# A change to a kernel

A Trainium2 kernel in Tile for eight cores. Each change is traced through the code before it is run; then its result is given, and at the end why.

## The inputs

From the reference program:

~~~python
kernel_name = 'mk_macaron_d1_jaxref_r4_6ec191'
_drawn_inputs = setup_float32
def setup_float32(seed: int=0):
    np.random.seed(seed)
    _w = jnp.asarray
    def _L0_attn_setup():
        import jax, jax.numpy as jnp
        import numpy as np
        import math
        D_MODEL = 256
        NUM_HEADS = 16
        HEAD_DIM = D_MODEL // NUM_HEADS
        key = jax.random.key(0)
        k_x, k_qkv, k_o = jax.random.split(key, 3)
        B, S = (2, 512)
        x = jax.random.normal(k_x, (B, S, D_MODEL), dtype=jnp.float32)
        sigma_qkv = math.sqrt(2.0 / (D_MODEL + 3 * D_MODEL))
        w_qkv = jax.random.truncated_normal(k_qkv, -3.0, 3.0, (3 * D_MODEL, D_MODEL), dtype=jnp.float32) * sigma_qkv
        sigma_o = math.sqrt(2.0 / (D_MODEL + D_MODEL))
        w_out = jax.random.truncated_normal(k_o, -3.0, 3.0, (D_MODEL, D_MODEL), dtype=jnp.float32) * sigma_o
        return {'x': x, 'w_qkv': w_qkv, 'w_out': w_out}
    _L0_attn_in = _L0_attn_setup()
    def _L0_ffn_setup():
        import jax, jax.numpy as jnp
        import numpy as np
        K = 2
        key = jax.random.key(0)
        ks = jax.random.split(key, 9)
        B, S, D, O, E = (4, 256, 256, 256, 8)
        sc = 0.02
        return {'x': jax.random.normal(ks[0], (B, S, D), dtype=jnp.float32), 'gate_w': jax.random.normal(ks[1], (D, E), dtype=jnp.float32) * sc, 'gate_b': jax.random.normal(ks[2], (E,), dtype=jnp.float32) * sc, 'w1': jax.random.normal(ks[3], (E, D, O), dtype=jnp.float32) * sc, 'b1': jax.random.normal(ks[4], (E, O), dtype=jnp.float32) * sc, 'w2': jax.random.normal(ks[5], (E, O, O), dtype=jnp.float32) * sc, 'b2': jax.random.normal(ks[6], (E, O), dtype=jnp.float32) * sc, 'w3': jax.random.normal(ks[7], (E, O, O), dtype=jnp.float32) * sc, 'b3': jax.random.normal(ks[8], (E, O), dtype=jnp.float32) * sc}
    _L0_ffn_in = _L0_ffn_setup()
    _d = {'L0_attn_x': _L0_attn_in['x'], 'L0_attn_w_qkv': _L0_attn_in['w_qkv'], 'L0_attn_w_out': _L0_attn_in['w_out'], 'L0_ffn_gate_w': _L0_ffn_in['gate_w'], 'L0_ffn_gate_b': _L0_ffn_in['gate_b'], 'L0_ffn_w1': _L0_ffn_in['w1'], 'L0_ffn_b1': _L0_ffn_in['b1'], 'L0_ffn_w2': _L0_ffn_in['w2'], 'L0_ffn_b2': _L0_ffn_in['b2'], 'L0_ffn_w3': _L0_ffn_in['w3'], 'L0_ffn_b3': _L0_ffn_in['b3']}
    _x0 = _d['L0_attn_x']
    _d['L0_attn_x'] = jax.random.normal(jax.random.fold_in(jax.random.key(0), 1), (1, 4096, 256), dtype=_x0.dtype)
    del _x0
    return _d
def setup_float32(seed=0):
    import zlib
    import numpy as np
    out = dict(_drawn_inputs(seed))
    spreads = {}
    factors = {'L0_ffn_gate_w': 8.0,
     'L0_ffn_gate_b': 8.0,
     'L0_ffn_w1': 8.0,
     'L0_ffn_b1': 8.0,
     'L0_ffn_w2': 8.0,
     'L0_ffn_b2': 8.0,
     'L0_ffn_w3': 8.0,
     'L0_ffn_b3': 8.0}
    for name, (base, spread) in spreads.items():
        noise = np.random.default_rng([zlib.crc32(name.encode()), seed]).standard_normal(out[name].shape)
        drawn = base * np.exp(spread * noise) if base else spread * noise
        out[name] = jnp.asarray(drawn.astype(out[name].dtype))
    for name, factor in factors.items():
        out[name] = (out[name] * factor).astype(out[name].dtype)
    return out
def setup_inputs():
    return {k: jnp.asarray(v).astype(jnp.bfloat16) for k, v in setup_float32(0).items()}
~~~

## The kernel

This version passes the check below. Parts that the changes do not touch are left out, as marked.

~~~python
from concourse import mybir
import concourse.bass as bass
BF = mybir.dt.bfloat16
F = mybir.dt.float32
U32 = mybir.dt.uint32
ACT = mybir.ActivationFunctionType
ALU = mybir.AluOpType
AX = mybir.AxisListType
ENG = mybir.EngineType
G = [list(range(8))]
EPS = 1e-5
THR = 3.5
MS = {ENG.PE, ENG.Activation, ENG.DVE}
def input_shard_spec():
    return {}
def kernel(tc, ins, outs):
    nc = tc.nc
    out = outs[0]
    ins = {n: t[tuple([slice(None)] * len(t.shape))] for n, t in ins.items()}
    x = ins["L0_attn_x"]
    wq, wo = ins["L0_attn_w_qkv"], ins["L0_attn_w_out"]
    def exchange(*items):
        with tc.collective(replica_groups=G, shared_outs=[d for d, _, _, _ in items], sems=len(items)) as cc:
            incs = [cc.remote_dma_broadcast_einops(d, s, remote_sem=sem, **{mode: pat}) for (d, s, mode, pat), sem in zip(items, cc.sems)]
            for (d, _, _, _), sem, inc in zip(items, cc.sems, incs):
                cc.wait_inc(sem, inc, acquire=[d])
    with tc.sbuf_pool(name="const", bufs=1) as cp, tc.sbuf_pool(name="work", bufs=2) as wp, \
            tc.psum_pool(name="psL", bufs=3) as pL, tc.psum_pool(name="psO", bufs=1) as pO, tc.psum_pool(name="psM", bufs=1) as pM:
        def L(shape, dt=F):
# ... lines 30 to 35 stand in the diff
        nc.scalar.dma_start(out=xb[:], in_=xv[:, bass.ds(pid, 1), :, :].rearrange("p r c d -> p (r c) d"))
        w = cp.tile([128, 8, 3, 2, 256], BF, name="w")
        bnat = cp.tile([8, 3, 256], BF, name="bnat")
        gwb = cp.tile([128, 2, 8], BF, name="gwb")
        b3bc = cp.tile([128, 8, 256], BF, name="b3bc")
        gbb = cp.tile([8, 1], BF, name="gbb")
        for i in range(3):
            nc.sync.dma_start(out=bnat[:, i, :], in_=ins["L0_ffn_b%d" % (i + 1)])
        wqn = cp.tile([128, 6, 256], BF, name="wqn")
        won = cp.tile([128, 2, 256], BF, name="won")
        for e in range(8):
            if e == 4:
                nc.sync.dma_start(out=wqn[:], in_=wq.rearrange("(m p) i -> p m i", p=128))
                nc.sync.dma_start(out=won[:], in_=wo.rearrange("(m p) i -> p m i", p=128))
            for i in range(3):
                nc.sync.dma_start(out=w[:, e, i, :, :], in_=ins["L0_ffn_w%d" % (i + 1)][e].rearrange("(k p) o -> p k o", p=128))
                if e == 0 and i == 0:
                    nc.sync.dma_start(out=gwb[:], in_=ins["L0_ffn_gate_w"].rearrange("(k p) e -> p k e", p=128))
                    nc.sync.dma_start(out=gbb[:], in_=ins["L0_ffn_gate_b"].unsqueeze(1))
            if e == 2:
                b3f = ins["L0_ffn_b3"].rearrange("e o -> (e o)").unsqueeze(0).to_broadcast([128, 2048])
                nc.sync.dma_start(out=b3bc[:].rearrange("p e o -> p (e o)"), in_=b3f)
# ... lines 58 to 60 left out
        ident = cp.tile([128, 128], BF, name="ident")
# ... lines 62 to 64 left out
        zeros = cp.tile([128, 384], BF, name="zeros")
# ... lines 66 to 68 left out
        nc.vector.memset(zeros[:], 0.0)
        nc.vector.memset(ones8f[:], 1.0)
        nc.vector.memset(mhalf[:], -0.5)
        nc.vector.tensor_copy(out=ident[:], in_=identf[:])
# ... lines 73 to 80 left out
        gbf = cp.tile([8, 1], F, name="gbf")
        bT = cp.tile([128, 3, 2, 8], F, name="bT")
        x1 = cp.tile([128, 4, 256], F, name="x1")
        x2 = cp.tile([128, 4, 256], F, name="x2")
        x2b = cp.tile([128, 4, 256], BF, name="x2b")
        hTb = cp.tile([128, 2, 512], BF, name="hTb")
        hTl = cp.tile([128, 2, 512], BF, name="hTl")
# ... lines 88 to 90 left out
        x2all = cp.tile([128, 4, 8, 256], BF, name="x2all")
# ... lines 92 to 94 left out
        QK, V = [], []
        for c in range(4):
            QK.append(cp.tile([128, 2, 8, 128], BF, name="QK%d" % c))
            V.append(cp.tile([128, 8, 48], BF, name="V%d" % c))
# ... lines 99 to 102 left out
        at = [cp.tile([128, 8, 32], BF, name="at%d" % c) for c in range(4)]
        stat1 = cp.tile([8, 1, 2], F, name="stat1")
        stat2 = cp.tile([8, 4, 2], F, name="stat2")
        safe = cp.tile([1, 1], mybir.dt.int32, name="safe")
        h32 = cp.tile([128, 4, 256], F, name="h32")
        def act_copy(o, i):
            nc.scalar.activation(out=o, in_=i, func=ACT.Copy)
        def dve_copy(o, i):
            nc.vector.tensor_copy(out=o, in_=i)
        def warm(k):
            p = M([128, 384])
            for _ in range(k):
                nc.tensor.matmul(p[:], lhsT=zeros[:, :128], rhs=zeros[:], start=True, stop=True)
        def ln_mv(srcs):
            n = len(srcs)
            st = wp.tile([128, 4, 6], F, name="st", bufs=4)
            mv = wp.tile([128, 4, 2], F, name="mv", bufs=4)
            for t in range(n):
                nc.vector.bn_stats(out=st[:, t, :], in_=srcs[t])
            for t in range(n):
                nc.vector.bn_aggr(out=mv[:, t, :], in_=st[:, t, :])
            return mv
        def ln_rs(mv, n, on_pool):
            rs = wp.tile([128, 4], F, name="rs", bufs=4)
            if on_pool:
                nc.gpsimd.tensor_scalar(out=rs[:, :n], in0=mv[:, :n, 1], scalar1=EPS, scalar2=None, op0=ALU.add)
                nc.gpsimd.tensor_tensor(out=rs[:, :n], in0=rs[:, :n], in1=mhalf[:, :n], op=ALU.pow)
            else:
                lv = wp.tile([128, 4], F, name="lv", bufs=4)
                nc.scalar.activation(out=lv[:, :n], in_=mv[:, :n, 1], func=ACT.Ln, bias=epst[:])
                nc.scalar.activation(out=rs[:, :n], in_=lv[:, :n], func=ACT.Exp, scale=-0.5)
# ... lines 134 to 183 stand in the diff
            for hh in (hTb, hTl):
                for k in range(2):
                    nc.tensor.matmul(p[:8, :n], lhsT=gwb[:, k, :], rhs=hh[:, k, c0 : c0 + n], start=i == 0, stop=i == 3)
                    i += 1
            nc.vector.tensor_scalar(out=lT[:, c0 : c0 + n], in0=p[:8, :n], scalar1=gbf[:], scalar2=None, op0=ALU.add)
        def gate2(ps, t0, nt):
            p = ps([128, 4, 8])
            for t in range(nt):
                nc.tensor.transpose(p[:, t, :], lT[:, (t0 + t) * 128 : (t0 + t + 1) * 128], identf[:8, :8])
            dve_copy(lt[:, t0 : t0 + nt, :], p[:, :nt, :])
        def stats(stat, c0, n):
            nm = wp.tile([8, 1], F, name="nm")
            ex = wp.tile([8, 512], F, name="ex", bufs=1)
            nc.vector.reduce_max(out=stat[:, 0:1], in_=lT[:, c0 : c0 + n], axis=AX.X)
# ... lines 198 to 204 stand in the diff
            av = allst[:].rearrange("p r (c f) -> p (r c) f", f=2)
            mz = wp.tile([8, 2], F, name="mz")
            nmg = wp.tile([8, 1], F, name="nmg")
            ew = wp.tile([8, 8 * ns], F, name="ew")
            nc.vector.reduce_max(out=mz[:, 0:1], in_=av[:, :, 0], axis=AX.X)
            nc.vector.tensor_scalar(out=nmg[:], in0=mz[:, 0:1], scalar1=-1.0, scalar2=None, op0=ALU.mult)
            nc.scalar.activation(out=ew[:], in_=av[:, :, 0], func=ACT.Exp, bias=nmg[:])
            yield
            es = wp.tile([8, 8 * ns], F, name="es")
            zs = wp.tile([8, 1], F, name="zs")
            nc.vector.tensor_tensor(out=es[:], in0=ew[:], in1=av[:, :, 1], op=ALU.mult)
            nc.vector.reduce_sum(out=zs[:], in_=es[:], axis=AX.X)
            nc.vector.reciprocal(out=mz[:, 1:2], in_=zs[:])
            dg = wp.tile([8, 2, 8], F, name="dg")
            nc.vector.tensor_tensor(out=dg[:], in0=identf[:8, :8].unsqueeze(1).to_broadcast([8, 2, 8]), in1=mz[:].unsqueeze(2).to_broadcast([8, 2, 8]), op=ALU.mult)
            yield
            p = ps([128, 2, 8])
            nc.tensor.matmul(p[:].rearrange("p a b -> p (a b)"), lhsT=ones8f[:], rhs=dg[:].rearrange("p a b -> p (a b)"), start=True, stop=True)
            a = wp.tile([128, 4, 8], F, name="a")
            nc.vector.tensor_tensor(out=a[:], in0=lt[:], in1=p[:, 0, :].unsqueeze(1).to_broadcast([128, 4, 8]), op=ALU.subtract)
            bcs = wp.tile([128, 8], F, name="bcs")
            dve_copy(bcs[:], p[:, 1, :])
            pr = wp.tile([128, 4, 8], F, name="pr")
            nc.scalar.activation(out=pr[:], in_=a[:], func=ACT.Exp)
            yield
            nc.vector.tensor_tensor(out=pr[:], in0=pr[:], in1=bcs[:].unsqueeze(1).to_broadcast([128, 4, 8]), op=ALU.mult)
            t8 = wp.tile([128, 4, 8], F, name="t8")
            for t in range(4):
                nc.vector.max(out=t8[:, t, :], in_=pr[:, t, :])
            ind = wp.tile([128, 4, 8], F, name="ind")
            nc.vector.tensor_tensor(out=ind[:], in0=pr[:], in1=t8[:, :, 1:2].to_broadcast([128, 4, 8]), op=ALU.is_ge)
# ... lines 236 to 242 stand in the diff
            act_copy(indT[:], p[:])
            box["indT"] = indT
            wt = wp.tile([128, 4, 8], F, name="wt")
            nc.vector.scalar_tensor_tensor(out=wt[:], in0=pr[:], scalar=-1.0, in1=ind[:], op0=ALU.mult, op1=ALU.mult)
            whl = wp.tile([128, 4, 8, 2], BF, name="whl", bufs=1)
            nc.vector.tensor_copy(out=whl[:, :, :, 0], in_=wt[:])
            nc.vector.tensor_tensor(out=whl[:, :, :, 1], in0=wt[:], in1=whl[:, :, :, 0], op=ALU.subtract)
            box["whl"] = whl
            yield
            p = ps([128, 8, 2])
            for t in range(4):
                nc.tensor.matmul(p[:].rearrange("p a b -> p (a b)"), lhsT=ones[:], rhs=whl[:, t].rearrange("p a b -> p (a b)"), start=t == 0, stop=t == 3)
            wsb = wp.tile([128, 8], F, name="wsb")
            nc.vector.tensor_reduce(out=wsb[:], in_=p[:], axis=AX.X, op=ALU.add)
            corr = wp.tile([128, 2, 8], F, name="corr")
# ... lines 258 to 308 stand in the diff
            for hh in range(2):
# ... lines 310 to 345 stand in the diff
            dve_copy(fs[:].rearrange("p a b -> p (a b)"), p[:])
            ok = wp.tile([128, 2], F, name="ok", bufs=1)
# ... lines 348 to 362 stand in the diff
            yield
            hb = wp.tile([128, 256], BF, name="hb", bufs=4)
            ln_apply(hb[:], px[:, c, :], mv, rs, 0)
            yield
            p = ps([128, 2, 128], BF)
            for k in range(2):
                nc.tensor.transpose(p[:, k, :], hb[:, k * 128 : (k + 1) * 128], ident[:])
            hT = wp.tile([128, 2, 128], BF, name="hT")
            dve_copy(hT[:], p[:])
            yield
            p = ps([128, 2, 2, 128])
            for hh in range(2):
# ... lines 375 to 381 stand in the diff
            yield
# ... lines 383 to 389 stand in the diff
        def qk(u, Ps):
            j, T = u
            off = max(0, T - 4 * j)
            lg = L([128, 2, 512])
            wd = 512 - off * 128
            for hh in range(2):
                b = 64 * hh
# ... lines 397 to 405 stand in the diff
            if T == 4 * j:
                ovs[j] = pO.tile([128, 4, 2, 48], F, name="ov")
                nc.tensor.matmul(ovs[j][:].rearrange("p a b c -> p (a b c)"), lhsT=zeros[:, :128], rhs=zeros[:], start=True, stop=False, skip_group_check=True)
            P = Ps.pop(u)
            for qt in range(off, 4):
                for hh in range(2):
                    nc.tensor.matmul(ovs[j][:, qt, hh, :], lhsT=P[:, hh, (qt - off) * 128 : (qt - off + 1) * 128], rhs=V[T // 8][:, T % 8, :], start=False, stop=last, skip_group_check=True)
            if last:
                r = wp.tile([128, 4, 2], F, name="r")
                ov = ovs.pop(j)
                nc.vector.reciprocal(out=r[:], in_=ov[:, :, :, 32])
                for hh in range(2):
                    nc.vector.tensor_tensor(out=Os[j // 2][:, 4 * (j % 2) : 4 * (j % 2) + 4, 16 * hh : 16 * hh + 16], in0=ov[:, :, hh, 16 * hh : 16 * hh + 16], in1=r[:, :, hh : hh + 1].to_broadcast([128, 4, 16]), op=ALU.mult)
        def attend(js, background, finished):
            units = [(j, T) for j in js for T in list(range(4 * j, 4 * j + 4)) + list(range(0, 4 * j))]
            Ps, ovs = {}, {}
            n = len(units)
# ... lines 423 to 437 stand in the diff
            p = ps([128, 2, 128], BF)
            av = at[c][:].rearrange("p r f -> p (r f)")
            for k in range(2):
                nc.tensor.transpose(p[:, k, :], av[:, k * 128 : (k + 1) * 128], ident[:])
            atT = wp.tile([128, 2, 128], BF, name="atT")
            dve_copy(atT[:], p[:])
            yield
            p = ps([128, 256])
            for k in range(2):
                nc.tensor.matmul(p[:], lhsT=atT[:, k, :], rhs=woT[:, k, :], start=k == 0, stop=k == 1)
            nc.vector.tensor_tensor(out=x2[:, c, :], in0=p[:], in1=x1[:, c, :], op=ALU.add)
            mv = ln_mv([x2[:, c, :]])
            rs = ln_rs(mv, 1, not fast)
            yield
            if not fast:
                yield
            h3 = wp.tile([128, 256], F, name="h3")
            ln_apply(h3[:], x2[:, c, :], mv, rs, 0)
            yield
            tr_hl(ps, h3, c, fast)
            if fast:
                act_copy(x2b[:, c, :], x2[:, c, :])
            else:
                nc.gpsimd.tensor_copy(out=x2b[:, c, :], in_=x2[:, c, :])
                exchange((x2all[:, c], x2b[:, c, :], "repeat", "R p f -> S p R f"))
            yield
            gate1(ps, c * 128, 128)
            yield
            gate2(ps, c, 1)
            stats(stat2[:, c], c * 128, 128)
            yield
# ... lines 469 to 527 stand in the diff
                for gidx in range(T // 4 + 1):
                    p = L([128, 2, 512])
                    for hh in range(2):
                        b = 64 * hh
                        nc.tensor.matmul(p[:, hh, :], lhsT=QK[T // 8][b : b + 16, 0, T % 8, :], rhs=QK[gidx // 2][b : b + 16, 1, 4 * (gidx % 2) : 4 * (gidx % 2) + 4, :], start=True, stop=True)
                    wd = min(512, (T - 4 * gidx + 1) * 128)
                    src = p[:, :, :wd]
                    if gidx == T // 4:
                        sc = wp.tile([128, 2, 512], F, name="sc", bufs=1)
                        act_copy(sc[:, :, :wd], src)
                        nc.gpsimd.affine_select(out=sc[:, :, wd - 128 : wd], in_=sc[:, :, wd - 128 : wd], pattern=[[0, 2], [-1, 128]], compare_op=ALU.is_ge, fill=-3.0e38, base=0, channel_multiplier=1)
                        src = sc[:, :, :wd]
                    nc.vector.reduce_max(out=mx[:, :, gidx], in_=src, axis=AX.X)
                m1 = wp.tile([128, 2], F, name="m1")
                nc.vector.reduce_max(out=m1[:], in_=mx[:, :, : T // 4 + 1], axis=AX.X)
                nc.vector.tensor_scalar(out=neg[:, :, T], in0=m1[:], scalar1=-1.0, scalar2=None, op0=ALU.mult)
            for hh in range(2):
                p = M([128, 128], BF)
                nc.tensor.transpose(p[:32, :], neg[:, hh, :], ident[:])
                nt = wp.tile([32, 128], BF, name="nt")
# ... lines 548 to 587 stand in the diff
~~~

## The check

Each version is built for the chip and then run in the instruction-level simulator with its race detector on. The run must end, and the outputs must be finite and agree with the reference within bounds. A version can fail by a data race, a semaphore race, a deadlock, NaN or inf, wrong values, a read of memory that it has not written, or a refusal by the build. The simulator fills memory that was never written with NaN and refuses most reads of bytes that still belong to an earlier tile. Tile gives a tile its slot at its first write; tiles of one tag take their slots in the order in which the code first writes them, while other ready work may be reordered; a deadlock over slots is found when the kernel is built. The race detector takes semaphore waits and drains, with what follows from them, as order. Queue order serves between TensorE's matmuls and transposes, except in the row-tile case below; on another engine it does not order a compute instruction's write after an earlier compute instruction's read, whatever the distance. It also counts as data races, when nothing orders them, two engines on one PSUM bank and 32-partition quadrant, reads included; two matmuls from different row tiles of one tiling mode into one bank and quadrant; and two Pool instructions in which different Q7 cores both read or both write the same 16 partitions, the cores being counted from each operand's start partition. A wait on an engine's compute instruction covers its earlier compute instructions. Most reads of SBUF or PSUM bytes last written under another tensor's name are refused, padding included.

## Change 1, to the kernel above

~~~diff
--- before.py
+++ after.py
@@ -30,6 +30,11 @@
             return pL.tile(shape, dt, name="lg", tag="lg")
         def M(shape, dt=F):
             return pM.tile(shape, dt, name="mm", tag="mm")
+        cache = {}
+        def C(shape, dt, name):
+            if name not in cache:
+                cache[name] = cp.tile(shape, dt, name=name)
+            return cache[name]
         pid = nc.scalar.partition_id()
         xb = cp.tile([128, 4, 256], BF, name="xb")
         xv = x[0].rearrange("(c r p) d -> p r c d", r=8, p=128)
@@ -134,50 +139,65 @@
             return rs
         def ln_apply(dst, src, mv, rs, t):
             nc.vector.tensor_scalar(out=dst, in0=src, scalar1=mv[:, t, 0:1], scalar2=rs[:, t : t + 1], op0=ALU.subtract, op1=ALU.mult)
-        def mlp(ps, t0, nt, split):
+        def mlp(t0, nt, split):
             c0, n = t0 * 128, nt * 128
             hs = {}
             def l12(e, layer):
-                src = hTb[:, :, c0 : c0 + n] if layer == 0 else hs[e, 0][:]
-                p = ps([128, 2, n])
-                h = wp.tile([128, 2, n], BF, name="h%d" % layer, tag="h%d_%d" % (layer, n), bufs=3)
-                for m in range(2):
-                    for k in range(2):
-                        nc.tensor.matmul(p[:, m, :], lhsT=w[:, e, layer, k, m * 128 : (m + 1) * 128], rhs=src[:, k, :], start=k == 0, stop=k == 1)
-                for m in range(2):
-                    bias = bT[:, layer, m, e : e + 1]
-                    if split and not (layer == 1 and m == 1):
-                        nc.scalar.activation(out=h[:, m, :], in_=p[:, m, :], func=ACT.Relu, bias=bias)
-                    else:
-                        nc.vector.tensor_scalar(out=h[:, m, :], in0=p[:, m, :], scalar1=bias, scalar2=0.0, op0=ALU.add, op1=ALU.max)
-                hs[e, layer] = h
+                def mm(p):
+                    src = hTb[:, :, c0 : c0 + n] if layer == 0 else hs[e, 0][:]
+                    for m in range(2):
+                        for k in range(2):
+                            nc.tensor.matmul(p[:, m * n : (m + 1) * n], lhsT=w[:, e, layer, k, m * 128 : (m + 1) * 128], rhs=src[:, k, :], start=k == 0, stop=k == 1)
+                def ev(p):
+                    h = wp.tile([128, 2, n], BF, name="h%d" % layer, tag="h%d_%d" % (layer, n), bufs=3)
+                    for m in range(2):
+                        bias = bT[:, layer, m, e : e + 1]
+                        src = p[:, m * n : (m + 1) * n]
+                        if split and not (layer == 1 and m == 1):
+                            nc.scalar.activation(out=h[:, m, :], in_=src, func=ACT.Relu, bias=bias)
+                        else:
+                            nc.vector.tensor_scalar(out=h[:, m, :], in0=src, scalar1=bias, scalar2=0.0, op0=ALU.add, op1=ALU.max)
+                    hs[e, layer] = h
+                return layer, e, mm, ev
             def l3(e):
-                h = hs.pop((e, 1))
-                hs.pop((e, 0))
-                p = ps([128, nt, 256])
-                for t in range(nt):
-                    for k in range(2):
-                        nc.tensor.matmul(p[:, t, :], lhsT=h[:, k, t * 128 : (t + 1) * 128], rhs=w[:, e, 2, k, :], start=k == 0, stop=k == 1)
-                for t in range(0, nt, 2):
-                    tt = min(2, nt - t)
-                    nc.vector.scalar_tensor_tensor(out=y[:, t0 + t : t0 + t + tt, e, :], in0=p[:, t : t + tt, :], scalar=-1.0, in1=b3bc[:, e, :].unsqueeze(1).to_broadcast([128, tt, 256]), op0=ALU.mult, op1=ALU.min)
+                def mm(p):
+                    h = hs.pop((e, 1))
+                    hs.pop((e, 0))
+                    for t in range(nt):
+                        for k in range(2):
+                            nc.tensor.matmul(p[:, t * 256 : (t + 1) * 256], lhsT=h[:, k, t * 128 : (t + 1) * 128], rhs=w[:, e, 2, k, :], start=k == 0, stop=k == 1)
+                def ev(p):
+                    for t in range(0, nt, 2):
+                        tt = min(2, nt - t)
+                        nc.vector.scalar_tensor_tensor(out=y[:, t0 + t : t0 + t + tt, e, :], in0=p[:, t * 256 : (t + tt) * 256].rearrange("p (t o) -> p t o", t=tt), scalar=-1.0, in1=b3bc[:, e, :].unsqueeze(1).to_broadcast([128, tt, 256]), op0=ALU.mult, op1=ALU.min)
+                return 2, e, mm, ev
+            steps = []
             for s in range(10):
                 if s < 8:
-                    l12(s, 0)
-                    yield 0, s
+                    steps.append(l12(s, 0))
                 if 1 <= s < 9:
-                    l12(s - 1, 1)
-                    yield 1, s - 1
+                    steps.append(l12(s - 1, 1))
                 if s >= 2:
-                    l3(s - 2)
-                    yield 2, s - 2
-        def tr_hl(ps, hsrc, c, act):
+                    steps.append(l3(s - 2))
+            return steps
+        def run_mlp(steps, ps, cols):
+            for layer, e, mm, ev in steps:
+                p = ps([128, cols])
+                mm(p)
+                ev(p)
+                yield layer, e
+        def tr_mm(ps, hsrc):
             p = ps([128, 2, 128])
             for k in range(2):
                 nc.tensor.transpose(p[:, k, :], hsrc[:, k * 128 : (k + 1) * 128], identf[:])
+            return p
+        def tr_lo(p, c):
             sl = slice(c * 128, (c + 1) * 128)
-            (act_copy if act else dve_copy)(hTb[:, :, sl], p[:])
             nc.vector.tensor_tensor(out=hTl[:, :, sl], in0=p[:], in1=hTb[:, :, sl], op=ALU.subtract)
+        def tr_hl(ps, hsrc, c, act):
+            p = tr_mm(ps, hsrc)
+            (act_copy if act else dve_copy)(hTb[:, :, c * 128 : (c + 1) * 128], p[:])
+            tr_lo(p, c)
         def gate1(ps, c0, n):
             p = ps([128, 512])
             i = 0
@@ -198,7 +218,7 @@
             nc.vector.tensor_scalar(out=nm[:], in0=stat[:, 0:1], scalar1=-1.0, scalar2=None, op0=ALU.mult)
             nc.scalar.activation(out=ex[:, :n], in_=lT[:, c0 : c0 + n], func=ACT.Exp, bias=nm[:], accum_out=stat[:, 1:2])
         def send_stats(stat, ns, which):
-            allst = cp.tile([8, 8, 2 * ns], F, name="allst%d" % which)
+            allst = C([8, 8, 2 * ns], F, "allst%d" % which)
             exchange((allst[:], stat[:].rearrange("p c f -> p (c f)"), "repeat", "R p f -> S p R f"))
             return allst
         def route(ps, which, allst, ns, box):
@@ -236,7 +256,7 @@
             indr = wp.tile([128, 4, 16, 8], BF, name="indr", bufs=1)
             nc.vector.tensor_scalar(out=indr[:], in0=ind[:].unsqueeze(2).to_broadcast([128, 4, 16, 8]), scalar1=0.5, scalar2=None, op0=ALU.mult)
             yield
-            indT = cp.tile([128, 4, 128], BF, name="indT%d" % which)
+            indT = C([128, 4, 128], BF, "indT%d" % which)
             p = ps([128, 4, 128], BF)
             for t in range(4):
                 nc.tensor.transpose(p[:, t, :], indr[:, t, :, :].rearrange("p a b -> p (a b)"), ident[:])
@@ -258,51 +278,50 @@
             nc.vector.tensor_tensor(out=corr[:], in0=bT[:, 2], in1=wsb[:].unsqueeze(1).to_broadcast([128, 2, 8]), op=ALU.mult)
             box["corr"] = corr
             yield
+        def vzero():
+            p = pO.tile([128, 2, 8, 12], F, name="ov")
+            nc.tensor.matmul(p[:].rearrange("p a b c -> p (a b c)"), lhsT=zeros[:, :128], rhs=zeros[:, :192], start=True, stop=False, skip_group_check=True)
+            return p
         def vacc(p, whl, e):
-            for m in range(2):
-                for t in range(4):
-                    nc.tensor.matmul(p[:, m, e, 0:2], lhsT=y[:, t, e, m * 128 : (m + 1) * 128], rhs=whl[:, t, e, :], start=t == 0, stop=t == 3)
+            for t in range(4):
+                for m in range(2):
+                    nc.tensor.matmul(p[:, m, e, 0:2], lhsT=y[:, t, e, m * 128 : (m + 1) * 128], rhs=whl[:, t, e, :], start=False, stop=t == 3, skip_group_check=True)
         def vgather(p, corr, which):
             vr = wp.tile([128, 2, 8], F, name="vr")
             nc.vector.tensor_reduce(out=vr[:], in_=p[:, :, :, 0:2], axis=AX.X, op=ALU.add)
-            vs = cp.tile([128, 16], F, name="vs%d" % which)
+            vs = C([128, 16], F, "vs%d" % which)
             nc.vector.tensor_tensor(out=vs[:].rearrange("p (m e) -> p m e", m=2), in0=vr[:], in1=corr[:], op=ALU.subtract)
-            vall = cp.tile([128, 2, 8, 8], F, name="vall%d" % which)
+            vall = C([128, 2, 8, 8], F, "vall%d" % which)
             exchange((vall[:], vs[:].rearrange("p (m e) -> p m e", m=2), "repeat", "R p m e -> S p m R e"))
             return vall
         def vsplit(ps, vall, which):
             p = ps([128, 2, 128])
             for m in range(2):
                 nc.tensor.transpose(p[:64, m, :], vall[:, m].rearrange("p r e -> p (r e)"), identf[:])
-            vh = cp.tile([128, 256], BF, name="vh%d" % which)
+            vh = C([128, 256], BF, "vh%d" % which)
             pf = p[:64].rearrange("p m o -> p (m o)")
             act_copy(vh[:64, :], pf)
             nc.vector.tensor_tensor(out=vh[64:128, :], in0=pf, in1=vh[:64, :], op=ALU.subtract)
             return vh
-        def ffn_rest(g, which, allst, ns, box, psr, vp, gap, extra):
+        def ffn_rest(g, which, allst, ns, box, psr, vp, gap, stride):
             r = route(psr, which, allst, ns, box)
             ready, done, n = [], 0, 0
             for layer, e in g:
                 n += 1
                 if layer == 2:
                     ready.append(e)
-                if n > gap:
-                    if next(r, 0) is None:
-                        continue
-                    if extra:
-                        extra.pop(0)()
-                    while "corr" in box and done < len(ready) - 1:
-                        vacc(vp, box["whl"], done)
-                        done += 1
+                if n > gap and (n - gap) % stride == 0:
+                    next(r, 0)
+                while "whl" in box and done < len(ready) - 1:
+                    vacc(vp, box["whl"], done)
+                    done += 1
             for _ in r:
                 pass
-            for f in extra:
-                f()
             while done < 8:
                 vacc(vp, box["whl"], done)
                 done += 1
-        def wq_tr(k):
-            p = M([128, 6, 128], BF)
+        def wq_tr(k, ps):
+            p = ps([128, 6, 128], BF)
             for m in range(6):
                 nc.tensor.transpose(p[:, m, :], wqn[:, m, k * 128 : (k + 1) * 128], ident[:])
             sv = p[:, 0:4, :].rearrange("p (j m) (s h d) -> p j m s h d", j=2, h=2, d=16)
@@ -310,36 +329,35 @@
                 for j in range(2):
                     (act_copy if j else dve_copy)(wqT[:, k, hh, j, :].rearrange("p (m s d) -> p m s d", m=2, d=16), sv[:, j, :, :, hh])
             act_copy(wvT[:, k, :].rearrange("p (m i) -> p m i", m=2), p[:, 4:6, :])
-        def wo_tr():
-            p = M([128, 2, 2, 128], BF)
+        def wo_tr(ps):
+            p = ps([128, 2, 2, 128], BF)
             for k in range(2):
                 for m in range(2):
                     nc.tensor.transpose(p[:, k, m, :], won[:, m, k * 128 : (k + 1) * 128], ident[:])
             act_copy(woT[:].rearrange("p k (m i) -> p k m i", m=2), p[:])
-        gr = cp.tile([128, 2, 4, 128], BF, name="gr")
-        fr = cp.tile([128, 4], F, name="fr")
-        def bound1():
+        gr = C([128, 2, 4, 128], BF, "gr")
+        fr = C([128, 4], F, "fr")
+        def bound():
             p = M([128, 4, 128])
             for i in range(4):
                 for k in range(2):
                     nc.tensor.matmul(p[:, i, :], lhsT=wqT[:, k, i // 2, i % 2, :], rhs=wqT[:, k, i // 2, i % 2, :], start=k == 0, stop=k == 1)
             nc.vector.tensor_tensor(out=gr[:, 0], in0=p[:], in1=blk[:].unsqueeze(1).to_broadcast([128, 4, 128]), op=ALU.mult)
-        def bound2():
+            yield
             p = M([128, 4, 128])
             for i in range(4):
                 nc.tensor.matmul(p[:, i, :], lhsT=gr[:, 0, i, :], rhs=gr[:, 0, i, :], start=True, stop=True)
             dve_copy(gr[:, 1], p[:])
-        def bound3():
+            yield
             p = M([128, 4, 128])
             for i in range(4):
                 nc.tensor.matmul(p[:, i, :], lhsT=gr[:, 1, i, :], rhs=gr[:, 1, i, :], start=True, stop=True)
             g4 = wp.tile([128, 4, 128], F, name="g4", bufs=1)
             nc.scalar.activation(out=g4[:], in_=p[:], func=ACT.Square)
             nc.vector.reduce_sum(out=fr[:], in_=g4[:], axis=AX.X)
-            frb = cp.tile([128, 4], BF, name="frb")
+            frb = C([128, 4], BF, "frb")
             dve_copy(frb[:], fr[:])
-            return frb
-        def bound4(frb):
+            yield
             p = M([128, 4])
             nc.tensor.matmul(p[:], lhsT=blk[:], rhs=frb[:], start=True, stop=True)
             fs = wp.tile([128, 2, 2], F, name="fs", bufs=1)
@@ -348,15 +366,14 @@
             nc.vector.tensor_tensor(out=ok[:], in0=fs[:, :, 0], in1=fs[:, :, 1], op=ALU.mult)
             okb = wp.tile([128, 2], BF, name="okb", bufs=1)
             nc.vector.tensor_scalar(out=okb[:], in0=ok[:], scalar1=THR, scalar2=None, op0=ALU.is_le)
-            oks = cp.tile([128, 1], BF, name="oks")
+            oks = C([128, 1], BF, "oks")
             nc.vector.tensor_tensor(out=oks[:], in0=okb[:, 0:1], in1=okb[:, 1:2], op=ALU.mult)
-            return oks
-        def bound5(oks):
+            yield
             p = M([1, 1])
             nc.tensor.matmul(p[:], lhsT=oks[:], rhs=ones[:, 0:1], start=True, stop=True)
             dve_copy(safe[:], p[:])
+            yield
         def qkv(px, c, ps, pre):
-            nc.tensor.matmul(px[:, c, :], lhsT=box1["indT"][:, c, :], rhs=box1["vh"][:], start=False, stop=True, skip_group_check=True)
             mv = ln_mv([px[:, c, :]])
             rs = ln_rs(mv, 1, False)
             act_copy(x1[:, c, :], px[:, c, :])
@@ -375,7 +392,7 @@
                 for j in range(2):
                     for k in range(2):
                         nc.tensor.matmul(p[:, hh, j, :], lhsT=wqT[:, k, hh, j, :], rhs=hT[:, k, :], start=k == 0, stop=k == 1)
-            qks = cp.tile([128, 2, 2, 128], BF, name="qks%d" % c)
+            qks = C([128, 2, 2, 128], BF, "qks%d" % c)
             dve_copy(qks[:, 0], p[:, 0])
             (act_copy if pre else dve_copy)(qks[:, 1], p[:, 1])
             exchange(*[(QK[c][64 * hh : 64 * hh + 16], qks[:, hh], "rearrange", "R (S d) x i -> S d x R i") for hh in range(2)])
@@ -383,7 +400,7 @@
             p = ps([128, 256])
             for k in range(2):
                 nc.tensor.matmul(p[:], lhsT=hT[:, k, :], rhs=wvT[:, k, :], start=k == 0, stop=k == 1)
-            vsd = cp.tile([128, 256], BF, name="vsd%d" % c)
+            vsd = C([128, 256], BF, "vsd%d" % c)
             (act_copy if pre else dve_copy)(vsd[:], p[:])
             exchange((V[c][:, :, 0:32], vsd[:].rearrange("p (s f) -> p s f", f=32), "rearrange", "R p S f -> S p R f"))
             yield
@@ -397,9 +414,12 @@
                 nc.tensor.matmul(lg[:, hh, :wd], lhsT=QK[T // 8][b : b + 64, 1, T % 8, :], rhs=QK[j // 2][b : b + 64, 0, 4 * (j % 2) + off : 4 * (j % 2) + 4, :], start=True, stop=True)
             P = wp.tile([128, 2, 512], BF, name="P", bufs=5)
             nc.scalar.activation(out=P[:, :, :wd], in_=lg[:, :, :wd], func=ACT.Exp, scale=0.25)
+            Ps[u] = P
+        def mask(u, Ps):
+            j, T = u
             if T >= 4 * j:
+                P = Ps[u]
                 nc.vector.tensor_tensor(out=P[:, :, :128], in0=P[:, :, :128], in1=cap[:].unsqueeze(1).to_broadcast([128, 2, 128]), op=ALU.min)
-            Ps[u] = P
         def pv(u, Ps, ovs, last):
             j, T = u
             off = max(0, T - 4 * j)
@@ -423,15 +443,19 @@
             qk(units[0], Ps)
             qk(units[1], Ps)
             for b in range(0, n, 2):
+                mask(units[b], Ps)
                 for i in (b + 2, b + 3):
                     if i < n:
                         qk(units[i], Ps)
                 for i in (b, b + 1):
                     last = i == n - 1 or units[i + 1][0] != units[i][0]
+                    if i == b + 1:
+                        mask(units[i], Ps)
                     pv(units[i], Ps, ovs, last)
                     if last:
                         finished(units[i][0])
-                    background()
+                    if i == b:
+                        background()
         def send_out(c):
             exchange((at[c][:], Os[c][:], "rearrange", "R p S f -> S p R f"))
         def piece(c, ps, fast):
@@ -469,59 +493,69 @@
         queue = []
         def background():
             while queue:
-                if next(queue[0], "end") == "end":
-                    queue.pop(0)
-                else:
+                q = queue[0]
+                if isinstance(q, list):
+                    if not q:
+                        queue.pop(0)
+                        continue
+                    p = M([128, 512])
+                    two = [q.pop(0) for _ in range(min(2, len(q)))]
+                    for i, (_, _, mm, _) in enumerate(two):
+                        mm(p[:, 256 * i : 256 * i + 256])
+                    for i, (_, _, _, ev) in enumerate(two):
+                        ev(p[:, 256 * i : 256 * i + 256])
                     return
+                if next(q, "end") != "end":
+                    return
+                queue.pop(0)
+            warm(2)
         def pause(k):
             for _ in range(k):
+                warm(2)
                 yield
         def finished(j):
             c = j // 2
-            if j % 2 == 1 and c > 0:
+            if j % 2 == 1:
                 send_out(c)
                 if c < 3:
-                    queue.extend([pause(5), piece(c, M, False), mlp(M, c, 1, False)])
-        nc.scalar.preload_act_table_set("natural_log_exp_and_others")
-        box1, box2 = {}, {}
-        with tc.manual_schedule(engines=MS):
-            warm(16)
-            mv = ln_mv([xb[:, t, :] for t in range(4)])
-            rs = ln_rs(mv, 4, False)
-            for t in range(4):
-                ln_apply(h32[:, t, :], xb[:, t, :], mv, rs, t)
-                tr_hl(L, h32[:, t, :], t, True)
-                if t == 0:
-                    p = M([128, 3, 2, 8], BF)
-                    for i in range(3):
-                        for m in range(2):
-                            nc.tensor.transpose(p[:, i, m, :], bnat[:, i, m * 128 : (m + 1) * 128], ident[:8, :8])
-                    dve_copy(bT[:], p[:])
-                warm(2)
-            dve_copy(gbf[:], gbb[:])
-            g = mlp(L, 0, 4, True)
-            next(g)
-            gate1(M, 0, 512)
-            next(g)
-            gate2(M, 0, 4)
-            stats(stat1[:, 0], 0, 512)
-            allst = send_stats(stat1, 1, 1)
-            vp = pO.tile([128, 2, 8, 12], F, name="ov")
-            hold = {}
-            ffn_rest(g, 1, allst, 1, box1, M, vp, 3, [lambda: wq_tr(0), lambda: wq_tr(1), wo_tr, bound1, bound2, lambda: hold.update(f=bound3()), lambda: hold.update(o=bound4(hold["f"])), lambda: bound5(hold["o"])])
-            vall = vgather(vp, box1["corr"], 1)
-            px = L([128, 4, 256])
-            for b in range(2):
-                nc.tensor.matmul(px[:, 2 * b : 2 * b + 2, :].rearrange("p c d -> p (c d)"), lhsT=ident[:], rhs=xb[:, 2 * b : 2 * b + 2, :].rearrange("p c d -> p (c d)"), start=True, stop=False, skip_group_check=True)
-            warm(8)
-            box1["vh"] = vsplit(M, vall, 1)
-            q = [qkv(px, c, L if c < 2 else M, c < 2) for c in range(4)]
-            for c in (0, 0, 1, 0, 1, 0, 0, 2, 2, 1, 1, 1, 3, 3):
-                next(q[c])
-            safe_r = nc.values_load(safe[0:1, 0:1], min_val=0, max_val=128)
-            queue.extend([q[2], q[3]])
-            attend([0, 1], background, finished)
-        with tc.If(safe_r < 128):
+                    queue.extend([pause(2), piece(c, M, False), mlp(c, 1, False)])
+        def rest():
+            attend(range(8), background, finished)
+            while queue:
+                background()
+            for _ in piece(3, L, True):
+                pass
+            allst = send_stats(stat2, 4, 2)
+            exchange((x2all[:, 3], x2b[:, 3, :], "repeat", "R p f -> S p R f"))
+            g = run_mlp(mlp(3, 1, True), L, 256)
+            vp = vzero()
+            box2 = {}
+            ffn_rest(g, 2, allst, 4, box2, M, vp, 7, 2)
+            iall = C([128, 4, 8, 128], BF, "iall")
+            vall = vgather(vp, box2["corr"], 2)
+            exchange((iall[:], box2["indT"][:], "repeat", "R p c i -> S p c R i"))
+            def group(i):
+                c, q4 = i // 2, (i % 2) * 4
+                p = L([128, 4, 256])
+                nc.tensor.matmul(p[:, 2:4, :].rearrange("p j d -> p (j d)"), lhsT=ident[:], rhs=x2all[:, c, q4 + 2 : q4 + 4, :].rearrange("p j d -> p (j d)"), start=True, stop=False, skip_group_check=True)
+                return p
+            ps = [group(i) for i in range(3)]
+            warm(4)
+            vh = vsplit(M, vall, 2)
+            ovw = out[0].rearrange("(c r p) d -> p c r d", r=8, p=128)
+            for i in range(8):
+                c, q4 = i // 2, (i % 2) * 4
+                p = ps[i]
+                for j in range(4):
+                    nc.tensor.matmul(p[:, j, :], lhsT=iall[:, c, q4 + j, :], rhs=vh[:], start=j < 2, stop=True, skip_group_check=True)
+                ot = wp.tile([128, 4, 256], BF, name="ot", bufs=4)
+                nc.vector.tensor_tensor(out=ot[:, 0:2, :], in0=p[:, 0:2, :], in1=x2all[:, c, q4 : q4 + 2, :], op=ALU.add)
+                nc.sync.dma_start(out=ovw[:, c, q4 : q4 + 2, :], in_=ot[:, 0:2, :])
+                act_copy(ot[:, 2:4, :], p[:, 2:4, :])
+                nc.sync.dma_start(out=ovw[:, c, q4 + 2 : q4 + 4, :], in_=ot[:, 2:4, :])
+                if i + 3 < 8:
+                    ps.append(group(i + 3))
+        def row_max():
             neg = wp.tile([128, 2, 32], BF, name="neg", bufs=1)
             for T in range(32):
                 mx = wp.tile([128, 2, 8], F, name="mx")
@@ -548,40 +582,51 @@
                 dve_copy(nt[:], p[:32, :])
                 for c in range(4):
                     nc.sync.dma_start(out=QK[c][64 * hh + 16 : 64 * hh + 17, 0, :, :], in_=nt[8 * c : 8 * c + 8, :])
-            attend([0, 1], lambda: None, lambda j: None)
+        nc.scalar.preload_act_table_set("natural_log_exp_and_others")
+        box1 = {}
         with tc.manual_schedule(engines=MS):
-            send_out(0)
-            queue.extend([pause(5), piece(0, M, False), mlp(M, 0, 1, False)])
-            attend([2, 3, 4, 5, 6, 7], background, finished)
-            while queue:
-                background()
-            for _ in piece(3, L, True):
-                pass
-            allst = send_stats(stat2, 4, 2)
-            exchange((x2all[:, 3], x2b[:, 3, :], "repeat", "R p f -> S p R f"))
-            g = mlp(L, 3, 1, True)
-            vp = pO.tile([128, 2, 8, 12], F, name="ov")
-            iall = cp.tile([128, 4, 8, 128], BF, name="iall")
-            ffn_rest(g, 2, allst, 4, box2, M, vp, 8, [lambda: exchange((iall[:], box2["indT"][:], "repeat", "R p c i -> S p c R i"))])
-            vall = vgather(vp, box2["corr"], 2)
-            def group(i):
-                c, q4 = i // 2, (i % 2) * 4
-                p = L([128, 4, 256])
-                nc.tensor.matmul(p[:, 2:4, :].rearrange("p j d -> p (j d)"), lhsT=ident[:], rhs=x2all[:, c, q4 + 2 : q4 + 4, :].rearrange("p j d -> p (j d)"), start=True, stop=False, skip_group_check=True)
-                return p
-            ps = [group(i) for i in range(3)]
-            warm(4)
-            vh = vsplit(M, vall, 2)
-            ovw = out[0].rearrange("(c r p) d -> p c r d", r=8, p=128)
-            for i in range(8):
-                c, q4 = i // 2, (i % 2) * 4
-                p = ps[i]
-                for j in range(4):
-                    nc.tensor.matmul(p[:, j, :], lhsT=iall[:, c, q4 + j, :], rhs=vh[:], start=j < 2, stop=True, skip_group_check=True)
-                ot = wp.tile([128, 4, 256], BF, name="ot", bufs=4)
-                nc.vector.tensor_tensor(out=ot[:, 0:2, :], in0=p[:, 0:2, :], in1=x2all[:, c, q4 : q4 + 2, :], op=ALU.add)
-                nc.sync.dma_start(out=ovw[:, c, q4 : q4 + 2, :], in_=ot[:, 0:2, :])
-                act_copy(ot[:, 2:4, :], p[:, 2:4, :])
-                nc.sync.dma_start(out=ovw[:, c, q4 + 2 : q4 + 4, :], in_=ot[:, 2:4, :])
-                if i + 3 < 8:
-                    ps.append(group(i + 3))
+            warm(12)
+            mv = ln_mv([xb[:, t, :] for t in range(4)])
+            rs = ln_rs(mv, 4, False)
+            pt = []
+            for t in range(4):
+                ln_apply(h32[:, t, :], xb[:, t, :], mv, rs, t)
+                pt.append(tr_mm(L if t < 3 else M, h32[:, t, :]))
+                act_copy(hTb[:, :, t * 128 : (t + 1) * 128], pt[t][:])
+                warm(1)
+            p = pO.tile([128, 3, 2, 8], BF, name="ov")
+            for i in range(3):
+                for m in range(2):
+                    nc.tensor.transpose(p[:, i, m, :], bnat[:, i, m * 128 : (m + 1) * 128], ident[:8, :8])
+            dve_copy(bT[:], p[:])
+            for t in range(4):
+                tr_lo(pt[t], t)
+            dve_copy(gbf[:], gbb[:])
+            g = run_mlp(mlp(0, 4, True), L, 1024)
+            next(g)
+            gate1(M, 0, 512)
+            next(g)
+            gate2(M, 0, 4)
+            stats(stat1[:, 0], 0, 512)
+            allst = send_stats(stat1, 1, 1)
+            vp = vzero()
+            ffn_rest(g, 1, allst, 1, box1, M, vp, 4, 2)
+            vall = vgather(vp, box1["corr"], 1)
+            px = L([128, 4, 256])
+            for b in range(2):
+                nc.tensor.matmul(px[:, 2 * b : 2 * b + 2, :].rearrange("p c d -> p (c d)"), lhsT=ident[:], rhs=xb[:, 2 * b : 2 * b + 2, :].rearrange("p c d -> p (c d)"), start=True, stop=False, skip_group_check=True)
+            for k in range(2):
+                wq_tr(k, (L, M)[k])
+            wo_tr(L)
+            box1["vh"] = vsplit(M, vall, 1)
+            for c in range(4):
+                nc.tensor.matmul(px[:, c, :], lhsT=box1["indT"][:, c, :], rhs=box1["vh"][:], start=False, stop=True, skip_group_check=True)
+            q = [qkv(px, c, L if c < 2 else M, c < 2) for c in range(4)]
+            for c in (0, 0, 1, 0, 1, 0, 0, 2, 2, 1, 1, 1, 3, 3):
+                next(q[c])
+            queue.extend([q[2], q[3], bound()])
+            rest()
+        safe_r = nc.values_load(safe[0:1, 0:1], min_val=0, max_val=128)
+        with tc.If(safe_r < 128):
+            row_max()
+            rest()
~~~

### Trace

**Step 1, the hunks in order.**
- `C` caches tiles of `cp` by name, so that code run twice reuses one tile.
- `mlp` now returns a list of steps `(layer, e, mm, ev)`. `run_mlp` drives it with one PSUM tile per step. `tr_hl` is split into `tr_mm` (PE into PSUM) and `tr_lo` (DVE, PSUM into `hTl`).
- `allst`, `indT`, `vs`, `vall`, `vh`, `gr`, `fr`, `frb`, `oks`, `qks` and `vsd` go through `C`.
- `vzero` opens the `ov` bank with zeros, and `vacc` accumulates with `start=False`. `ffn_rest` gets a stride.
- `wq_tr` and `wo_tr` take a pool, and `bound` becomes one generator. The `px` matmul leaves `qkv`.
- `mask` is split from `qk`, and `background` runs once per two units.
- `background` takes lists in pairs over one `mm` tile. `pause` and an empty queue call `warm(2)`.
- The tail becomes `rest()`, called once always and once more inside the If after `row_max()`.
- The prologue keeps four transposes in `pt`, moves the bias transposes to `pO`, and delays `tr_lo`.

**Step 2, the paired MLP steps.** Could a pair hold a step and its own input? With A, B, C for layers 0, 1, 2, the list is A0 A1 B0 A2 B1 C0 A3 B2 C1 A4 B3 C2 …, 24 entries. First pairs: (A0,A1), (B0,A2), (B1,C0). C0 needs B0, evacuated a pair earlier. Middle: (A5,B4) needs A4 from (C1,A4), and (B5,C4) needs A5 and B4. Last: (C5,B7), where B7 needs A7 from (A7,B6), then (C6,C7), where C7 needs B7. Every input is a full pair old, so `hs[e, 0][:]` and `hs.pop((e, 1))` find their keys.

**Step 3, PSUM use in a pair.** `p = M([128, 512])` is 2 KiB, one bank. Each step takes 256 columns, in groups such as `start=k == 0, stop=k == 1`. A later start clears the bank's bits but not its data, as the Trainium skill's PSUM page says, and each earlier group is already complete. The wide case `[128, 1024]` has 512 columns per `m`, one bank each, so no matmul crosses a bank.

**Step 4, `vzero` and `vacc`.** 2·8·12 = 192 columns are covered by `rhs=zeros[:, :192]` with `start=True`. That sets the bits over zeros, so the `start=False` matmuls of `vacc` add onto zero. With `t` outside `m`, groups interleave, but none starts again. `y` for expert `done` is written before use, because `ready.append(e)` follows the step and `done < len(ready) - 1` stays behind it. Sound.

**Step 5, chunk order in `attend(range(8), …)`.** Is `QK[2]` written before it is read? j = 0..3 give 4 + 8 + 12 + 16 = 40 units, hence about 20 `background` calls before j = 4. The chosen order gives `q[0]` and `q[1]` five `next` calls each, and `q[2]` and `q[3]` two each, leaving three each. `queue.extend([q[2], q[3], bound()])` finishes both within about six calls. `safe` is written by the last part of `bound`, and `while queue: background()` drains it before `values_load`. No early read.

**Step 6, the split mask.** `mask(units[b], Ps)` and `mask(units[i], Ps)` for `i == b + 1` each come before that unit's `pv`, so every diagonal unit is capped once.

**Step 7, the new prologue.** `pM` is made with `bufs=1`, and every `M(...)` has tag `mm`; `warm` itself starts with `p = M([128, 384])`. The loop reads:
`pt.append(tr_mm(L if t < 3 else M, h32[:, t, :]))`
`act_copy(hTb[:, :, t * 128 : (t + 1) * 128], pt[t][:])`
`warm(1)`
- t = 0: `pt[0]` takes `lg` slot 0, and `warm(1)` takes the `mm` slot. Nobody reads that warm tile, so it is released after its matmul.
- t = 1 and t = 2: `lg` slots 1 and 2, with a warm tile in `mm` each time.
- t = 3: `pt[3]` takes the only `mm` slot. The ACT copy reads it. Then `warm(1)` asks for a new `mm` tile, whose first write is a PE matmul.

Is `pt[3]` finished by then? No: `for t in range(4): tr_lo(pt[t], t)` stands after the bias block and reads it as `in0=p[:]`. So the warm matmul must wait for the DVE subtract of `pt[3]`.

**Step 8, can that subtract run first?** Between the two stand, in code order, six PE transposes into `p = pO.tile([128, 3, 2, 8], BF, name="ov")` and `dve_copy(bT[:], p[:])`. All are under `with tc.manual_schedule(engines=MS)`, and `MS` holds PE, Activation and DVE. By its name and use, these engines keep the written order.
- PE: … transposes of `pt[3]`, the warm matmul (waits for release of `pt[3]`), six bias transposes.
- DVE: … `dve_copy(bT)` (waits for the bias transposes), `tr_lo` 0, 1, 2, 3.

The warm matmul waits for `tr_lo(pt[3], 3)`, which stands behind `dve_copy(bT)`, which waits for the bias transposes, which stand behind the warm matmul. The cycle closes. A scheduler free to move the bias transposes ahead could escape it, but the context fixes the order of exactly these engines.

**Step 9, was this hazard present before?** The old loop called `tr_hl(L, …)`, all on `lg` with both reads at once, and its `M` tile for the biases was read by `dve_copy(bT[:], p[:])` before `warm(2)`. No `mm` tile stayed open across another. The t = 3 fallback to `M` introduces it.

**Step 10, the remaining places.** `rest()` inside the If now contains exchanges, and the printed lines do not show how the builder treats collectives there. `px` holds one `lg` slot while `wq_tr`, `wo_tr` and the `qkv` steps share the other two and `mm`; those tiles are read at once. `group` holds three `lg` tiles, and a fourth is asked for only after `p` of trip i has been read by DVE and ACT. `tr_hl` inside `piece` finishes its tile before the next `M`. These close.

**Step 11, weighing.** The arithmetic and the pairing hold. The fault met first is the single `mm` slot, needed by `warm(1)` at t = 3 while `pt[3]` still has a later reader behind work queued after that matmul. It is independent of data and lies in the prologue, so the build should find the cycle. The remaining doubt is how strictly the manual schedule holds the written order. The forecast is a deadlock over slots.

Verdict before the run: it deadlocks (chance of passing: 8 in 100).

### Result

The version deadlocked.

~~~text
concourse.bass_interp.DeadlockException: Deadlock detected!
Tile mm_280 (needed by I-281, InstMatmult from kernel.py::120) is waiting for a slot of tag 'mm' (without tag= or offset=, a tile's tag is its name) of pool 'psM' (bufs=1); all of that tag's slots are held by mm_276.
If the tiles on a line above must be live at the same time, raise bufs= for their tag or give some of them another tag.
Core 0, ins I-283, InstMatmult from kernel.py::600 deadlocked waiting for instruction I-281, InstMatmult from kernel.py::120 to start in instruction I-283
Core 0, ins I-284, InstMatmult from kernel.py::600 deadlocked waiting for instruction I-283, InstMatmult from kernel.py::600 to start in instruction I-284
Core 0, ins I-285, InstMatmult from kernel.py::600 deadlocked waiting for instruction I-284, InstMatmult from kernel.py::600 to start in instruction I-285
Core 0, ins I-287, InstMatmult from kernel.py::600 deadlocked waiting for instruction I-284, InstMatmult from kernels/tile_own_e
~~~

## Trying a fix

Steps 7 and 8 found this. `mm_276` is `pt[3]`, holding the one `psM` slot; `mm_280` is the tile of `warm(1)` at t = 3, whose matmul is I-281, line 120. The line-600 instructions are the bias transposes queued behind it. The last line is cut.

~~~diff
--- before.py
+++ after.py
@@ -594,5 +594,6 @@
                 pt.append(tr_mm(L if t < 3 else M, h32[:, t, :]))
                 act_copy(hTb[:, :, t * 128 : (t + 1) * 128], pt[t][:])
-                warm(1)
+                if t < 3:
+                    warm(1 + t // 2)
             p = pO.tile([128, 3, 2, 8], BF, name="ov")
             for i in range(3):
~~~

The fourth warm matmul now precedes `pt[3]`, so the count of four stays, and no `mm` tile is requested until every `tr_lo` is queued. The bias transposes use `ov`, so the cycle opens. PSUM stays at 6 + 1 + 1 banks. Later slots close on paper. The main remaining risk is the second `rest()`, with its collectives inside the If and outside the manual schedule, which the first fault may have hidden. Chance of passing: 66 in 100.

The patched version passed the check.

The run confirms that the `mm` slot was the fault and that the collectives under the If build; the patched version was not run on a chip. The patch cures the fault: `pt[3]` keeps its slot, and no `mm` tile is requested until its `tr_lo` is queued. It gives up only the place of one `warm` matmul, now before the transposes of t = 3 instead of after them. The printed code shows no other place to mend.

## Why change 1 failed

A tile holds its slot until its last access, read or write, is done, and `psM` has one slot for every `M(...)` tile, `warm` included. The slot rule comes from the message, the engine order from the code under `tc.manual_schedule(engines=MS)`. Before the change, both reads of each transposed tile followed at once and the tile came from `L`, so no `mm` tile waited for later DVE work.

On a chip. The build stops while the instructions are being ordered, so no program exists and nothing reaches a chip.

The trace in hindsight. The forecast was right. Steps 7 and 8 decided it, and they hold. Step 9 correctly finds that the old loop left no `mm` tile open. The recounts hold: 24 list entries, 40 units for j = 0 to 3, 192 columns in `vzero`, six bias transposes.

Step 8 reads the fixed order from the name `manual_schedule`, which is an inference; the message bears it out for PE, while its printed lines show nothing of DVE. Step 10 leaves open the exchanges inside the If. The failing build does not settle that question, but the patched version has the same `rest()` there and passed the check, so it builds. The printed output does not tell whether the simulated run entered that arm.

To carry over. When a change delays the last read of a tile or moves the tile to another tag, list every later request for its tag, helpers such as `warm` included, up to that read, and find any request that has no free slot among the tag's `bufs`. If engine order is fixed, follow what the read stands behind on its own engine and see whether it leads back to that request.
